# A change to a kernel

A Trainium2 kernel in raw Bass. Each change is traced through the code before it is run; then its result is given, and at the end why.

## The inputs

From the reference program:

~~~python
kernel_name = 'mk_prb_d1_jaxref_r2_8f5741'
~~~

The reference program's inputs, by name, type and shape:

~~~text
L0_attn_x: float32 [2, 4096, 512]
L0_attn_qkv_weight: float32 [1536, 512]
L0_attn_proj_weight: float32 [512, 512]
L0_attn_proj_bias: float32 [512]
L0_ffn_enc_w: float32 [512, 1024]
L0_ffn_enc_b: float32 [1024]
L0_ffn_s2c_w: float32 [1024, 64]
L0_ffn_s2c_b: float32 [64]
L0_ffn_r_w1: float32 [64, 64]
L0_ffn_r_b1: float32 [64]
L0_ffn_r_w2: float32 [64, 8]
L0_ffn_r_b2: float32 [8]
L0_ffn_e_w1: float32 [8, 64, 512]
L0_ffn_e_b1: float32 [8, 512]
L0_ffn_e_w2: float32 [8, 512, 64]
L0_ffn_e_b2: float32 [8, 64]
L0_ffn_c2s_w: float32 [64, 1024]
L0_ffn_c2s_b: float32 [1024]
L0_ffn_dec_w: float32 [1024, 512]
L0_ffn_dec_b: float32 [512]
L0_ffn_ln_g: float32 [512]
L0_ffn_ln_b: float32 [512]
~~~

## The kernel

This version passes the check below. Parts that the changes do not touch are left out, as marked.

~~~python
from contextlib import ExitStack
import concourse.bass as bass
from concourse import mybir
ALU = mybir.AluOpType
ACT = mybir.ActivationFunctionType
AX = mybir.AxisListType
F32 = mybir.dt.float32
F32R = mybir.dt.float32r
P = 128
BATCH, SEQ, DIM = 2, 4096, 512
TOK = BATCH * SEQ
BLK = 512
NB = TOK // BLK
NT = BLK // P
KC = DIM // P
HID = 1024
HC = HID // P
MOE = 64
NE = 8
EH = 512
EC = EH // P
NJ = NE * EC
HEADS, HD = 32, 16
HG = P // HD
LN_EPS = 1e-5
DEN_EPS = 1e-15
DEC_ORDER = (2, 0, 1, 3)
COLUMNS = (("enc_b", HC), ("c2s_b", HC), ("e_b1", NJ), ("r_b1", 1), ("s2c_b", 1), ("r_b2", NE))
COLS = sum(n for _, n in COLUMNS)
SMALL = P + NE + P
def wait(eng, sem, value):
    if isinstance(value, int) and value <= 0:
        return
    eng.wait_ge(sem, value)
def f32(ap):
    return ap.bitcast(F32)
class Bench:
    def __init__(self, nc, ctx, tag):
        self.nc, self.ctx, self.tag = nc, ctx, tag
    def sb(self, name, shape, dt=F32):
        return self.ctx.enter_context(self.nc.sbuf_tensor(self.tag + name, shape, dt))
    def first_use(self, name, shape):
        with self.nc.sbuf_tensor(self.tag + name, shape, F32) as t:
            return t
    def psum(self, name):
        return self.ctx.enter_context(self.nc.psum_tensor(self.tag + name, [P, 512], F32))
    def sem(self, name):
        return self.ctx.enter_context(self.nc.semaphore(self.tag + name))
def pass3(pe, out, w_hi, w_lo, x_hi, x_lo, start, stop):
    pe.matmul(out, w_hi, x_hi, start=start, stop=False)
    pe.matmul(out, w_lo, x_hi, start=False, stop=False)
    return pe.matmul(out, w_hi, x_lo, start=False, stop=stop)
class Branch:
    def __init__(self, nc, b, d):
        self.out = b.sb("out", [P, NT, DIM])
        self.gain = b.sb("ln_g", [P, DIM])
        self.half_down = b.sb("half_down", [P, NT])
        self.st, self.mv = b.sb("st2", [P, NT, 6]), b.sb("mv2", [P, NT, 2])
        self.ve, self.rs = b.sb("ve2", [P, NT]), b.sb("rs2", [P, NT])
        self.eps4, self.held = b.sb("eps4", [P, NT]), b.sb("held", [P, NT])
        self.dram = d["ffn"]
        self.dec_out, self.fstat, self.fmv, self.fve, self.frs, self.fnorm, self.scaled, self.stored = (
            b.sem(n) for n in ("dec_out", "fstat", "fmv", "fve", "frs", "fnorm", "scaled", "out_stored"))
    def hold(self, dve, k, sem, value):
        dve.wait_ge(sem, value)
        dve.memset(self.held[:, k:k + 1], 0.0)
    def stats_dve(self, dve, blk, k):
        dve.wait_ge(self.dec_out, blk * NT + DEC_ORDER.index(k) + 1)
        dve.bn_stats(self.st[:, k, :], self.out[:, k, :]).then_inc(self.fstat, 1)
        if k == NT - 1:
            self.hold(dve, 1, self.fstat, blk * NT + NT)
            for t in range(NT):
                dve.bn_aggr(self.mv[:, t, :], self.st[:, t, :]).then_inc(self.fmv, 1)
    def stats_pool(self, pool, blk):
        pool.wait_ge(self.fmv, blk * NT + NT)
        wait(pool, self.fnorm, blk * NT)
        pool.tensor_tensor(self.ve[:, :], self.mv[:, :, 1], self.eps4[:, :], ALU.add).then_inc(self.fve, 1)
        pool.wait_ge(self.fve, blk + 1)
        pool.tensor_tensor(self.rs[:, :], self.ve[:, :], self.half_down[:, :], ALU.pow).then_inc(self.frs, 1)
    def norm_dve(self, dve, blk, k):
        dve.wait_ge(self.frs, blk + 1)
        dve.wait_ge(self.fmv, blk * NT + NT)
        dve.tensor_scalar(self.out[:, k, :], self.out[:, k, :], self.mv[:, k, 0:1], self.rs[:, k:k + 1],
                          ALU.subtract, ALU.mult).then_inc(self.fnorm, 1)
    def scale_pool(self, pool, blk, k):
        pool.wait_ge(self.fnorm, blk * NT + k + 1)
        pool.tensor_tensor(self.out[:, k, :], self.out[:, k, :], self.gain[:, :], ALU.mult).then_inc(self.scaled, 1)
    def store(self, sp, blk):
        sp.wait_ge(self.scaled, blk * NT + NT)
        sp.dma_start(self.dram[bass.ds(blk * NT, NT), :, :].rearrange("t p c -> p t c"), self.out[:, :, :])\
            .then_inc(self.stored, 16)
def ffn_weights(b, branch):
    w = {}
    w["e1_raw"] = b.first_use("e1_raw", [P, NE * EH])
    w["e1"] = b.sb("e1", [P, NE * EH], F32R)
    w["enc_h"] = b.sb("enc_h", [P, KC, HID], F32R)
    w["enc_raw"] = b.first_use("enc_raw", [P, KC, HID])
    w["enc_l"] = b.sb("enc_l", [P, KC, HID], F32R)
    w["dec_h"] = b.sb("dec_h", [P, HC, DIM], F32R)
    w["dec_raw"] = b.first_use("dec_raw", [P, HC, DIM])
    w["dec_l"] = b.sb("dec_l", [P, HC, DIM], F32R)
    w["s2c_h"] = b.sb("s2c_h", [P, HC, P], F32R)
    w["s2c_raw"] = b.first_use("s2c_raw", [P, HC, P])
    w["s2c_l"] = b.sb("s2c_l", [P, HC, P], F32R)
    w["e2"] = b.sb("e2", [P, NJ, P], F32R)
    w["c2s_raw"] = b.first_use("c2s_raw", [P, HID])
    w["c2s"] = b.sb("c2s", [P, HID], F32R)
    w["r1"] = b.sb("r1", [P, P], F32R)
    w["r2"] = b.sb("r2", [P, NE], F32R)
    w["b2h"], w["b2l"] = b.sb("b2h", [2 * NE, P], F32R), b.sb("b2l", [2 * NE, P], F32R)
    w["twice"] = b.sb("twice", [P, P], F32R)
    w["pick"] = b.sb("pick", [2 * NE, NE], F32R)
    w["ident"] = b.sb("ident", [P, P], F32)
    w["ones"] = b.sb("ones", [P, 2], F32R)
# ... lines 115 to 129 left out
def load_x(sp, d, w, blk):
    sp.dma_start(w["x"][:, :, :], d["x"][bass.ds(blk * NT, NT), :, :].rearrange("t p c -> p t c"))\
        .then_inc(w["x_in"], 16)
def ffn_constants(nc, d, w):
    with ExitStack() as ctx:
# ... lines 135 to 143 left out
        def _(sp):
            load_x(sp, d, w, 0)
            sp.wait_ge(w["x_in"], 16)
            for c in range(KC):
                sp.dma_start(w["enc_raw"][:, c, :], d["enc_w"][:, c * HID:(c + 1) * HID]).then_inc(w["enc_in"][c], 16)
            sp.dma_start(w["s2c_raw"][:, :, :], d["s2c_w"][:, :].rearrange("p (c n) -> p c n", c=HC))\
                .then_inc(w["s2c_in"], 16)
# ... lines 151 to 156 left out
            def diagonal(t, base):
                nonlocal n
                wait(pool, drawn, n)
                pool.affine_select(out=t, in_=t, compare_op=ALU.not_equal, fill=1.0, base=base,
                                   pattern=[[-1, t.shape[1]]], channel_multiplier=1).then_inc(drawn, 1)
                n += 1
# ... lines 163 to 170 left out
        def _(dve):
# ... lines 172 to 184 left out
            dve.tensor_copy(w["pick_bias"][:, :], pbf[:, :]).then_inc(const_copied, 1)
            dve.tensor_copy(w["ones"][:, :], onesf[:, :]).then_inc(const_copied, 1)
            dve.wait_ge(small_in, 16)
            dve.tensor_copy(w["r1"][:, :], r_w1).then_inc(const_copied, 1)
# ... lines 189 to 197 left out
            dve.tensor_scalar(w["enc_b"], w["enc_b"], 0.5, None, ALU.mult).then_inc(const_copied, 1)
            dve.tensor_scalar(w["c2s_b"], w["c2s_b"], 0.5, None, ALU.mult).then_inc(const_copied, 1)
            dve.wait_ge(drawn, 6)
            dve.tensor_copy(w["twice"][:, :], twicef[:, :]).then_inc(const_copied, 1)
            dve.tensor_copy(w["pick"][:, :], pickf[:, :]).then_inc(const_copied, 1)
            dve.wait_ge(const_copied, 12)
AHEAD = ("enc_part", "enc", "s2c", "cont")
TWO_AHEAD = ("load_x", "ln_stats", "ln_norm", "turn", "xt", "xsplit")
BEHIND = ("dec_end", "fin_stats", "fin_norm")
LAG = 4
def ffn_steps():
    at = {}
    def put(j, *steps):
        at.setdefault(j, []).extend(steps)
    for q in range(4):
# ... lines 213 to 231 left out
    steps = [("load_x", 0), ("dec_end", 2), ("rt1", 0), ("e1", 0), ("dec_end", 0), ("e1", 1), ("enc_part", 0),
             ("enc_part", 1), ("e1", 2), ("enc_part", 2), ("e1", 3), ("enc_part", 3), ("logits", 0), ("enc", 0)]
# ... lines 234 to 237 left out
        steps += at.get(j, [])
    parts = HC * KC
    steps += [("enc_part", parts - 3), ("acc", 0), ("enc_part", parts - 2), ("s2c", HC - 2), ("turn", 0), ("xt", 0),
              ("turn", 1), ("dup", 0), ("enc_part", parts - 1), ("xt", 1), ("turn", 2), ("xsplit", 0), ("c2s", 0),
              ("enc", HC - 1), ("dec_bias", 0), ("dec_bias", 1), ("dec_bias", 3), ("turn", 3), ("c2s", 1), ("xt", 2),
              ("dec_bias", 2), ("xsplit", 1)]
    behind_dec = {0: [("s2c", HC - 1), ("xt", 3), ("xsplit", 2)], 1: [("xsplit", 3)], 2: [("cont", 0)]}
    for k in range(HC):
        steps.append(("dec", k))
        if k + 2 < HC:
            steps.append(("c2s", k + 2))
        steps += behind_dec.get(k, [])
    for name, number in (("enc_part", parts), ("enc", HC), ("s2c", HC), ("e1", NJ), ("dec_end", NT)):
        assert [k for n, k in steps if n == name] == ([2, 0, 1, 3] if name == "dec_end" else list(range(number)))
    return steps
SPLITS = ([("enc", c) for c in range(KC)] + [("s2c", 0)] + [("e1", q) for q in range(4)] + [("e2", q) for q in range(2)]
          + [("c2s", 0)] + [("dec", q) for q in range(4)])
def ffn_prologue_steps():
    def norm(i):
        return [("ln_stats", t, i) for t in range(NT)] + [("ln_norm", t, i) for t in range(NT)]
    def turns(i, *between):
        steps = []
        for c in range(KC):
            steps += [("turn", c, i), ("xt", c, i)] + [(*b, i) for b in between[c:c + 1]] + [("xsplit", c, i)]
        return steps
    def splits(*names):
        return [("split_w", n, -1) for n, (name, _) in enumerate(SPLITS) if name in names]
    enc, s2c, e1, e2, c2s, dec = (splits(name) for name in ("enc", "s2c", "e1", "e2", "c2s", "dec"))
    stats, normed = norm(-1)[:NT], norm(-1)[NT:]
    steps = norm(-2) + turns(-2, *[s[:2] for s in enc]) + [("load_x", 0, -1), ("load_rest", 0, -1)]
    behind = [s2c + e1[0:1], e1[1:3], e1[3:4] + [("s2c_sum", 0, -1)], stats + e2[0:1], normed + e2[1:2], c2s + dec[0:1],
              dec[1:3], dec[3:4]]
    for m in range(HC):
        steps += [("enc_part", m * KC + c, -1) for c in range(KC)] + [("enc", m, -1)] + behind[m]
        if m >= 2:
            steps.append(("s2c", m - 2, -1))
    return steps + [("s2c", HC - 2, -1)] + turns(-1) + [("s2c", HC - 1, -1), ("cont", 0, -1), ("dec_sum", 0, -1)]
def run_ffn(nc, d, w, branch, ahead):
    with ExitStack() as ctx:
        b = Bench(nc, ctx, "f_")
        x = w["x"]
        xt = b.sb("xt", [P, 2, BLK])
        xh, xl = b.sb("xh", [P, KC, BLK], F32R), b.sb("xl", [P, KC, BLK], F32R)
        sp_t, sph, spl = b.sb("sp_t", [P, 2, BLK]), b.sb("sph", [P, 2, BLK], F32R), b.sb("spl", [P, 2, BLK], F32R)
# ... lines 282 to 284 left out
        cont, conth, contl = b.sb("cont", [P, BLK]), b.sb("conth", [P, BLK], F32R), b.sb("contl", [P, BLK], F32R)
# ... lines 286 to 290 left out
        ve, rs = b.sb("ve", [P, NT]), b.sb("rs", [P, NT])
        lg, lgm, ex = b.sb("lg", [P, NT, NE]), b.sb("lgm", [P, NT, NE]), b.sb("ex", [P, NT, NE])
        top, left = b.sb("top", [P, NT, NE]), b.sb("left", [P, NT, 2 * NE])
        picked, comb = b.sb("picked", [P, NT, NE]), b.sb("comb", [P, NT, NE])
        comb_r = b.sb("comb_r", [P, NT, NE], F32R)
        s4 = b.sb("s4", [P, 5, NT])
        eps, eps4 = b.sb("eps", [P, NT]), branch.eps4
        bE, bD = [b.psum(f"E{i}") for i in range(2)], [b.psum(f"D{i}") for i in range(4)]
        bS, bG = b.psum("S"), b.psum("G")
        bX = [bD[0], bD[1], bG]
        sem = b.sem
        x_in, out_stored, dec_out = w["x_in"], branch.stored, branch.dec_out
        w_in = {("enc", c): w["enc_in"][c] for c in range(KC)}
        w_in[("s2c", 0)] = w["s2c_in"]
        for name, q in SPLITS:
            if (name, q) not in w_in:
                w_in[(name, q)] = sem(f"{name}_in{q}")
        dec_b_in, wh_out, wl_out, summed, biased = (sem(n) for n in (
            "dec_b_in", "wh_out", "wl_out", "summed", "biased"))
        xt_stored = [sem("xt_stored0"), sem("xt_stored1")]
        turned, enc_done, s2c_done, rt1_done, logits_done = (sem(n) for n in (
            "turned", "enc_done", "s2c_done", "rt1_done", "logits_done"))
        combt_done, spread_done, e1_done, e2_done, dup_done, c2s_done, dec_done = (sem(n) for n in (
            "combt_done", "spread_done", "e1_done", "e2_done", "dup_done", "c2s_done", "dec_done"))
        xt_out, sp_out, rate_out, cont_out, rh_out, exp_out = (sem(n) for n in (
# ... lines 316 to 322 left out
        rhh_out, rhl_out, route, z_out, acch_out, accl_out, moel_out = (sem(n) for n in (
            "rhh_out", "rhl_out", "route", "z_out", "acch_out", "accl_out", "moel_out"))
        last_out = sem("last_out")
        xeps = sem("xeps")
        xve, xrs, acc_out = sem("xve"), sem("xrs"), sem("acc_out")
        def split_of(name, q):
            if name == "enc":
                return w["enc_raw"][:, q, :], w["enc_h"][:, q, :], w["enc_l"][:, q, :]
            if name == "s2c":
                return w["s2c_raw"][:, :, :], w["s2c_h"][:, :, :], w["s2c_l"][:, :, :]
            if name == "e2":
                s = slice(q * NJ // 2, (q + 1) * NJ // 2)
                return e2_raw[:, s, :], w["e2"][:, s, 0:MOE], w["e2"][:, s, MOE:P]
            if name == "dec":
                s = slice(2 * q, 2 * q + 2)
                return w["dec_raw"][:, s, :], w["dec_h"][:, s, :], w["dec_l"][:, s, :]
            s = slice(q * 1024, (q + 1) * 1024)
            return w[name + "_raw"][:, s], w[name][:, s]
        def rounded(n):
            s = slice(n % 2 * 2, n % 2 * 2 + 2)
            return hidh[MOE:P, s, :].rearrange("p a b -> p (a b)")
        steps = ffn_steps()
# ... lines 345 to 380 left out
        def first(i):
            return isinstance(i, int) and i < 0
        def enc_bank(m, i):
            return bD[2 + m % 2] if first(i) else bD[2]
        DEC = HC - 1 + NT
        @block.sync
        def _(sp):
            def load(name, q, source):
                sp.dma_start(split_of(name, q)[0], source).then_inc(w_in[(name, q)], 16)
            def columns(name, q, n):
                return d[name][:, q * n:(q + 1) * n]
            def store_xt(blk, c):
                sp.wait_ge(xt_out, blk * KC + c + 1)
                sp.dma_start(d["xt"][:, bass.ds(blk * KC * BLK + c * BLK, BLK)],
                             xt[:, c % 2, :]).then_inc(xt_stored[c % 2], 16)
            def step(name, k, i, e):
                if name == "load_x":
                    sp.wait_ge(turned, (i + 2) * KC)
                    load_x(sp, d, w, i + 2)
                if name == "load_rest":
                    for q in range(2):
                        load("e2", q, columns("e_w2", q, 1024).rearrange("p (j n) -> p j n", n=MOE))
                    load("c2s", 0, d["c2s_w"][:, :])
                    sp.dma_start(comb_b[:, 0, :], d["dec_b"][:, :]).then_inc(dec_b_in, 16)
                    for q in range(4):
                        load("dec", q, columns("dec_w", q, 1024).rearrange("p (c n) -> p c n", n=DIM))
# ... lines 407 to 410 left out
                if name == "e1" and k == NJ - 1 and isinstance(i, int) and i == NB - 1:
                    sp.wait_ge(enc_done, NB * HC)
                    for h in range(2):
                        sp.wait_ge(xt_stored[h], 16 * NB * KC // 2)
                    sp.dma_start(ahead["xt"][:, 0:KC * BLK], d["xt"][:, 0:KC * BLK]).then_inc(ahead["xt_in"][0], 16)
                    sp.wait_ge(e1_done, NB * NJ)
                    for h in range(2):
                        sp.dma_start(ahead["wkv"][h], d["wkv"][h]).then_inc(ahead["wkv_in"][h], 16)
# ... lines 419 to 426 left out
        def _(pe):
            def take_e(e):
                bank, had = e
                if had is not None:
                    name, k, i = had
                    if name == "turn":
                        pe.wait_ge(xt_out, (i + 2) * KC + k + 1)
                    else:
                        pe.wait_ge(hid_out, i * NJ + k + 1)
                return bE[bank]
            def step(name, k, i, e):
# ... lines 438 to 444 left out
                elif name == "enc_part":
                    blk = i + 1
                    m, c = divmod(k, KC)
                    if m == 0:
                        pe.wait_ge(xl_out, blk * KC + c + 1)
                        if first(i):
                            pe.wait_ge(wl_out, c + 1)
                    bank = enc_bank(m, i)
                    if c == 0:
                        wait(pe, sp_out, blk * HC + m - (1 if first(i) else 0))
                        if m == 0:
                            wait(pe, dec_out, (i - 1) * NT + 1)
                    s = slice(m * P, (m + 1) * P)
                    mm = pass3(pe, bank[:, :], w["enc_h"][:, c, s], w["enc_l"][:, c, s], xh[:, c, :], xl[:, c, :],
                               c == 0, c == KC - 1)
                    if c == KC - 1:
                        mm.then_inc(enc_done, 1)
                elif name == "s2c_sum":
                    pe.wait_ge(wl_out, SPLITS.index(("s2c", 0)) + 1)
                    for c in range(HC):
                        pe.matmul(bG[:, 0:2], w["s2c_h"][:, c, :], w["ones"][:, 0:2], start=(c == 0), stop=False)
                        m = pe.matmul(bG[:, 0:2], w["s2c_l"][:, c, :], w["ones"][:, 0:2], start=False,
                                      stop=(c == HC - 1))
                    m.then_inc(summed, 1)
                elif name == "dec_sum":
                    pe.wait_ge(wl_out, len(SPLITS))
                    pe.wait_ge(cont_out, 1)
                    for c in range(HC):
                        pe.matmul(bS[:, :], w["ones"][:, 0:1].broadcast_to([P, P]), w["dec_h"][:, c, :], start=(c == 0), stop=False)
                        m = pe.matmul(bS[:, :], w["ones"][:, 0:1].broadcast_to([P, P]), w["dec_l"][:, c, :], start=False,
                                      stop=(c == HC - 1))
                    m.then_inc(summed, 1)
                elif name == "s2c":
                    blk = i + 1
                    if k == 0 and isinstance(i, int) and i == 0:
                        pe.wait_ge(biased, 2)
                    pe.wait_ge(spl_out, blk * HC + k + 1)
                    if k == 0:
                        wait(pe, cont_out, blk)
                    pass3(pe, bS[:, :], w["s2c_h"][:, k, :], w["s2c_l"][:, k, :], sph[:, k % 2, :], spl[:, k % 2, :],
                          k == 0, k == HC - 1).then_inc(s2c_done, 1)
                elif name == "rt1":
                    pe.wait_ge(contl_out, i + 1)
                    wait(pe, rate_out, i * HC)
                    pe.matmul(bG[:, :], w["r1"][:, :], conth[:, :], start=True, stop=False)
                    pe.matmul(bG[:, :], w["r1"][:, :], contl[:, :], start=False, stop=True).then_inc(rt1_done, 1)
                elif name == "logits":
                    pe.wait_ge(rhl_out, i + 1)
                    for t in range(NT):
                        s = slice(t * P, (t + 1) * P)
# ... lines 495 to 502 left out
                elif name == "spread":
# ... lines 504 to 508 left out
                    pe.matmul(bD[3][:, :], w["pick"][:, k:k + 1].broadcast_to([2 * NE, P]), w["rows"][0:2 * NE, :],
                              start=True, stop=True).then_inc(spread_done, 1)
                elif name == "e1":
                    bank = take_e(e)
                    s = slice(k * P, (k + 1) * P)
                    pe.matmul(bank[:, :], w["e1"][:, s], conth[:, :], start=True, stop=False)
                    pe.matmul(bank[:, :], w["e1"][:, s], contl[:, :], start=False, stop=True).then_inc(e1_done, 1)
                elif name == "e2":
                    expert, q = divmod(k, EC)
                    pe.wait_ge(hidl_out, i * NJ + k + 1)
                    if q == 0 and expert < 2:
                        wait(pe, dec_out, (i - 1) * NT + expert + 2)
# ... lines 521 to 535 left out
                elif name == "c2s":
# ... lines 537 to 540 left out
                    pe.matmul(bG[:, :], w["c2s"][:, s], midh[:, :], start=True, stop=False)
                    pe.matmul(bG[:, :], w["c2s"][:, s], midl[:, :], start=False, stop=True).then_inc(c2s_done, 1)
                elif name == "dec_bias":
                    if k == 0:
                        if isinstance(i, int) and i == 0:
                            pe.wait_ge(biased, 4)
                        pe.wait_ge(z_out, i * NE + NE)
                    elif k == 2 and not (isinstance(i, int) and i == NB - 1):
# ... lines 549 to 566 left out
        def _(act):
            def step(name, k, i, e):
                if name == "split_w":
                    act.wait_ge(w_in[SPLITS[k]], 16)
                    raw, hi, *lo = split_of(*SPLITS[k])
                    if lo:
                        act.activation(hi, raw, ACT.Copy).then_inc(wh_out, 1)
                    else:
                        wait(act, wl_out, k - 1)
                        act.activation(rounded(k), raw[MOE:P, :], ACT.Copy)
                        act.activation(hi[0:MOE, :], raw[0:MOE, :], ACT.Copy).then_inc(wh_out, 1)
                elif name == "dec_sum":
                    act.wait_ge(wl_out, len(SPLITS))
                elif name == "xt":
                    blk = i + 2
                    n = blk * KC + k
                    act.wait_ge(turned, n + 1)
                    if not (isinstance(n, int) and n < 2):
                        act.wait_ge(xl_out, n - 1)
                        act.wait_ge(xt_stored[k % 2], (blk * KC // 2 + k // 2) * 16)
                    act.activation(xt[:, k % 2, :], bE[e[0]][:, :], ACT.Copy).then_inc(xt_out, 1)
                elif name == "enc":
                    n = (i + 1) * HC + k
                    act.wait_ge(enc_done, n + 1)
                    wait(act, spl_out, n - 1)
                    act.activation(sp_t[:, k % 2, :], enc_bank(k, i)[:, :], ACT.Tanh,
                                   bias=w["enc_b"][:, k:k + 1], scale=0.5).then_inc(sp_out, 1)
                    act.wait_ge(sp_out, n + 1)
                    wait(act, s2c_done, n - 1)
                    act.activation(sph[:, k % 2, :], sp_t[:, k % 2, :], ACT.Copy).then_inc(sph_out, 1)
                elif name == "cont":
                    blk = i + 1
                    act.wait_ge(s2c_done, blk * HC + HC)
                    if first(i):
                        act.wait_ge(biased, 1)
                    wait(act, rhl_out, blk)
                    act.activation(cont[:, :], bS[:, :], ACT.Identity, bias=w["s2c_b"], scale=0.5)\
                        .then_inc(cont_out, 1)
                elif name == "rt1":
                    act.wait_ge(rt1_done, i + 1)
                    act.wait_ge(contl_out, i + 1)
                    act.activation(cont[:, :], bG[:, :], ACT.Relu, bias=w["r_b1"]).then_inc(rh_out, 1)
                elif name == "route" and k == 0:
                    act.wait_ge(route, i * 16 + 3)
                    act.activation(ex[:, :, :], lgm[:, :, :], ACT.Exp).then_inc(exp_out, 1)
                elif name == "comb_t":
                    act.wait_ge(combt_done, i + 1)
                    if isinstance(i, int) and i == 0:
                        act.wait_ge(biased, 4)
                    wait(act, dup_done, i)
                    act.activation(w["rows"][0:2 * NE, :], bG[0:2 * NE, :], ACT.Copy).then_inc(combrow_out, 1)
                elif name == "spread":
                    n = i * NE + k
                    act.wait_ge(spread_done, n + 1)
                    wait(act, z_out, n - 1)
                    act.activation(comb_b[:, k % 2, :], bD[3][:, :], ACT.Copy).then_inc(combb_out, 1)
                elif name == "e1":
                    n = i * NJ + k
                    act.wait_ge(e1_done, n + 1)
                    if k >= 2:
                        act.wait_ge(hidl_out, n - 1)
# ... lines 628 to 631 left out
                    if k % 2:
# ... lines 633 to 635 left out
                        else:
                            wait(act, dec_done, i * DEC)
                        act.activation(hidh[:, k % 4, :], hid[:, k % 2, :], ACT.Copy).then_inc(hidh_act, 1)
                elif name == "dup":
                    act.wait_ge(dup_done, i + 1)
                    act.activation(midh[:, :], bG[:, :], ACT.Copy).then_inc(moeh_out, 1)
                elif name == "c2s":
                    n = i * HC + k
# ... lines 644 to 646 left out
                    else:
                        act.wait_ge(hidl_out, i * NJ + NJ - 1 + k)
                        if k % 2:
                            act.wait_ge(hidh_act, i * (NJ // 2) + NJ // 2)
                    act.activation(hid[:, k % 2, :], bG[:, :], ACT.Tanh, bias=w["c2s_b"][:, k:k + 1], scale=0.5)\
                        .then_inc(rate_out, 1)
# ... lines 653 to 661 left out
        def _(dve):
            def hold(k, sem, value):
                branch.hold(dve, k, sem, value)
            def split(src, hi, lo, hi_sem, lo_sem, n):
                dve.tensor_copy(hi, src).then_inc(hi_sem, 1)
                dve.wait_ge(hi_sem, n)
                dve.tensor_tensor(lo, src, f32(hi), ALU.subtract).then_inc(lo_sem, 1)
            def step(name, k, i, e):
                if name == "split_w":
                    dve.wait_ge(wh_out, k + 1)
                    raw, hi, *lo = split_of(*SPLITS[k])
                    if lo:
                        dve.tensor_tensor(lo[0], raw, f32(hi), ALU.subtract).then_inc(wl_out, 1)
                    else:
                        dve.tensor_tensor(hi[MOE:P, :], raw[MOE:P, :], f32(rounded(k)), ALU.subtract)\
                            .then_inc(wl_out, 1)
                elif name == "s2c_sum":
                    dve.wait_ge(summed, 1)
                    dve.scalar_tensor_tensor(out=w["s2c_b"], in0=bG[:, 0:1], scalar=0.5, in1=w["s2c_b"],
                                             op0=ALU.mult, op1=ALU.add).then_inc(biased, 1)
                elif name == "dec_sum":
                    dve.wait_ge(summed, 2)
                    dve.wait_ge(dec_b_in, 16)
                    dve.scalar_tensor_tensor(out=z[:, 0, :], in0=comb_b[:, 0, :], scalar=2.0, in1=bS[:, :],
                                             op0=ALU.mult, op1=ALU.add).then_inc(biased, 1)
                    dve.wait_ge(biased, 2)
                    dve.tensor_copy(w["rows"][64:P, :], z[64:P, 0, :]).then_inc(biased, 1)
                    dve.wait_ge(biased, 3)
                    dve.tensor_tensor(w["rows"][96:P, :], z[96:P, 0, :], f32(w["rows"][96:P, :]),
                                      ALU.subtract).then_inc(biased, 1)
                elif name == "ln_stats":
                    blk = i + 2
# ... lines 694 to 711 left out
                elif name == "enc":
                    n = (i + 1) * HC + k
                    dve.wait_ge(sph_out, n + 1)
                    wait(dve, s2c_done, n - 1)
                    dve.tensor_tensor(spl[:, k % 2, :], sp_t[:, k % 2, :], f32(sph[:, k % 2, :]), ALU.subtract)\
                        .then_inc(spl_out, 1)
                elif name == "cont":
                    blk = i + 1
                    dve.wait_ge(cont_out, blk + 1)
                    wait(dve, e1_done, blk * NJ)
                    split(cont[:, :], conth[:, :], contl[:, :], conth_out, contl_out, blk + 1)
                elif name == "rt1":
                    dve.wait_ge(rh_out, i + 1)
                    wait(dve, c2s_done, i * HC)
                    split(cont[:, :], midh[:, :], midl[:, :], rhh_out, rhl_out, i + 1)
                elif name == "route":
                    r = i * 16
                    wide = [P, NT, NE]
                    def over(q):
                        return s4[:, q, :].unsqueeze(2).broadcast_to(wide)
                    def after(n, ins):
                        ins.then_inc(route, 1)
                        dve.wait_ge(route, r + n)
# ... lines 735 to 768 left out
                elif name == "e1":
# ... lines 770 to 774 left out
                    if k % 2:
                        dve.wait_ge(hidh_act, i * (NJ // 2) + k // 2 + 1)
                    else:
                        dve.wait_ge(hid_out, n + 1)
                        dve.tensor_copy(hidh[:, k % 4, :], hid[:, k % 2, :]).then_inc(hidh_dve, 1)
                        dve.wait_ge(hidh_dve, i * (NJ // 2) + k // 2 + 1)
                    dve.tensor_tensor(hidl[:, k % 4, :], hid[:, k % 2, :], f32(hidh[:, k % 4, :]), ALU.subtract)\
                        .then_inc(hidl_out, 1)
                elif name == "z":
                    e = k
                    dve.wait_ge(e2_done, i * NJ + e * EC + EC)
                    dve.wait_ge(combb_out, i * NE + e + 1)
                    if e == 0:
# ... lines 788 to 800 left out
                elif name == "dup":
                    dve.wait_ge(moeh_out, i + 1)
                    dve.tensor_tensor(midl[:, :], bG[:, :], f32(midh[:, :]), ALU.subtract).then_inc(moel_out, 1)
                elif name == "c2s":
                    n = i * HC + k
# ... lines 806 to 839 left out
VW = 2 * P + 2
# ... lines 841 to 844 left out
    def then(ins):
        nonlocal done
        done += 1
        ins.then_inc(kv["closed"], 1)
        dve.wait_ge(kv["closed"], done)
# ... lines 850 to 863 left out
def run_keyvalue(nc, d, kv, att, branch, ahead):
    with ExitStack() as ctx:
# ... lines 866 to 869 left out
        xt = [ahead["xt"][:, i * KC * BLK:(i + 1) * KC * BLK].rearrange("p (c n) -> p c n", c=KC) for i in range(2)]
# ... lines 871 to 883 left out
        wh_out, wl_out, consts, ready = (b.sem(n) for n in ("wh_out", "wl_out", "consts", "ready"))
        xh_out, xl_out, k_done, v_done, vk_done = (b.sem(n) for n in ("xh_out", "xl_out", "k_done", "v_done", "vk_done"))
        kh_out, kl_out, vh_out, vl_out = (b.sem(n) for n in ("kh_out", "kl_out", "vh_out", "vl_out"))
        summed, cleared = b.sem("summed"), b.sem("cleared")
        PAIRS = NB // 2
        PER_SEQ = PAIRS // BATCH
        TP = 2 * NT
# ... lines 891 to 926 left out
            def tile(n, j):
                act.wait_ge(k_done, n + 1)
                if isinstance(n, int):
                    wait(act, vk_done, n - 1)
                else:
                    act.wait_ge(vk_done, n - 1)
                act.activation(kh[:, j % 2, :], bK[j % 2][:, :], ACT.Relu).then_inc(kh_out, 1)
                act.wait_ge(v_done, n + 1)
                act.activation(v[:, j % 2, :, 0:P], bV[j % 2][:, :].rearrange("p (g f) -> p g f", g=KC), ACT.Relu)\
                    .then_inc(vh_out, 1)
# ... lines 937 to 966 left out
            def outer(n, j, p):
                if isinstance(n, int) and n == 0:
                    pe.wait_ge(ready, 2)
                pe.wait_ge(kl_out, n + 1)
                pe.wait_ge(vl_out, n + 1)
                if j == 0:
                    wait(pe, summed, p * KC)
                for g in range(KC):
                    s = slice(g * P, (g + 1) * P)
                    pe.matmul(bA[g][:, 0:VW], kh[:, j % 2, s], v[:, j % 2, g, :], start=(j == 0), stop=False)
                    m = pe.matmul(bA[g][:, 0:VW], kl[:, j % 2, s], v[:, j % 2, g, :], start=False, stop=(j == TP - 1))
                m.then_inc(vk_done, 1)
            def pair(p):
                for j in range(TP + 1):
                    if j < TP:
                        if j % NT == 0 and not (j == 0 and isinstance(p, int)):
                            pe.wait_ge(xl_out, (p * 2 + j // NT + 1) * KC)
                        project(p * TP + j, j)
                    if j:
                        outer(p * TP + j - 1, j - 1, p)
# ... lines 987 to 991 left out
            def split_x(p, h, c, n):
                if c == 0:
                    dve.wait_ge(x_in[h], p * 16 + 16)
                    wait(dve, v_done, (p - 1) * TP + (h + 1) * NT)
                dve.tensor_copy(xh[h][:, c, :], xt[h][:, c, :]).then_inc(xh_out, 1)
                dve.wait_ge(xh_out, n + 1)
                dve.tensor_tensor(xl[h][:, c, :], xt[h][:, c, :], f32(xh[h][:, c, :]), ALU.subtract)\
                    .then_inc(xl_out, 1)
            def tile(n, j):
                dve.wait_ge(kh_out, n + 1)
                dve.scalar_tensor_tensor(out=kl[:, j % 2, :], in0=bK[j % 2][:, :], scalar=0.0,
                                         in1=f32(kh[:, j % 2, :]), op0=ALU.max, op1=ALU.subtract).then_inc(kl_out, 1)
                dve.wait_ge(vh_out, n + 1)
                dve.scalar_tensor_tensor(out=v[:, j % 2, :, P:2 * P],
                                         in0=bV[j % 2][:, :].rearrange("p (g f) -> p g f", g=KC), scalar=0.0,
                                         in1=f32(v[:, j % 2, :, 0:P]), op0=ALU.max, op1=ALU.subtract)\
                    .then_inc(vl_out, 1)
# ... lines 1009 to 1062 left out
        xt = att["xt"]
# ... lines 1064 to 1073 left out
        sem = b.sem
# ... lines 1075 to 1084 left out
        def blocks(eng, body):
            half = NB // BATCH
            body(0, 0, attend=False)
            body(1, 0)
            with eng.Fori(2, half) as i:
                body(i, 0)
            body(half, 0)
            with eng.Fori(half + 1, NB - 1) as i:
                body(i, 1)
            body(NB - 1, 1, more=False)
            body(NB, 1, more=False, ahead=False)
# ... lines 1096 to 1098 left out
            def load_xt(i):
                sp.dma_start(xt[:, :, :], d["xt"][:, bass.ds(i * KC * BLK, KC * BLK)]
                             .rearrange("p (c n) -> p c n", c=KC)).then_inc(xt_in, 16)
            def load_x(j, t):
                sp.dma_start(x[:, t, :], d["x"][bass.ds(j * NT + t, 1), :, :].rearrange("t p c -> (t p) c"))\
                    .then_inc(x_in[t], 16)
            def load_f(j):
                sp.dma_start(f[:, :, :], d["ffn"][bass.ds(j * NT, NT), :, :].rearrange("t p c -> p t c"))\
                    .then_inc(f_in, 16)
# ... lines 1108 to 1144 left out
            def body(i, s, ahead=True, attend=True, more=True):
                if attend:
                    j = i - 1
                    pool.wait_ge(f_in, j * 16 + 16)
                    for t in range(NT):
                        pool.wait_ge(x_in[t], j * 16 + 16)
                        pool.tensor_tensor(x[:, t, :], x[:, t, :], f[:, t, :], ALU.add).then_inc(xf_out, 1)
                        pool.wait_ge(xf_out, j * NT + t + 1)
                        pool.tensor_tensor(x[:, t, :], x[:, t, :], bias[:, :], ALU.add).then_inc(xfb_out, 1)
# ... lines 1154 to 1156 left out
            def split_x(i):
                act.wait_ge(xt_in, i * 16 + 16)
                wait(act, q_done, i * KC)
                for c in range(KC):
                    act.activation(xh[:, c, :], xt[:, c, :], ACT.Copy).then_inc(xh_out, 1)
# ... lines 1162 to 1192 left out
            def attention(i, m, s):
                n = (i - 1) * KC + m
                pe.wait_ge(rcl_out, i)
                wait(pe, rb_out, n)
                pe.matmul(bR[:, :], fan[:, m, :], rc2[:, :], start=True, stop=True).then_inc(fan_done, 1)
                wait(pe, at_out, n - 1)
                pass3(pe, bN[m % 2][:, :], kv["numh"][s][:, m, :], kv["numl"][s][:, m, :],
                      qh[:, m, :], ql[:, m, :], True, True).then_inc(num_done, 1)
            def query(i, m):
                n = i * KC + m
                wait(pe, ql_out, n - 1)
                for c in range(KC):
                    if m == 0:
                        pe.wait_ge(xl_out, i * KC + c + 1)
                    o = slice(m * P, (m + 1) * P)
                    k = pass3(pe, bQ[m % 2][:, :], wqh[:, c, o], wql[:, c, o], xh[:, c, :], xl[:, c, :],
                              c == 0, c == KC - 1)
                k.then_inc(q_done, 1)
            def denominators(i, s):
                if isinstance(i, int) and i == NB // BATCH:
                    s = 1
                pe.wait_ge(ql_out, i * KC + KC)
                wait(pe, dsum_out, i)
                if isinstance(i, int) and i == 0:
                    pe.wait_ge(kv["closed"], BATCH * (6 + 2 * KC))
                for g in range(KC):
                    pe.matmul(bDen[:, :], kv["den"][s][:, g, :], qh[:, g, :], start=(g == 0), stop=False)
                    k = pe.matmul(bDen[:, :], kv["den"][s][:, g, :], ql[:, g, :], start=False, stop=(g == KC - 1))
                k.then_inc(den_done, 1)
# ... lines 1222 to 1248 left out
            def split_x(i, c):
                dve.wait_ge(xh_out, i * KC + c + 1)
                dve.tensor_tensor(xl[:, c, :], xt[:, c, :], f32(xh[:, c, :]), ALU.subtract).then_inc(xl_out, 1)
            def out_tile(i, t):
                j = i - 1
                dve.wait_ge(proj_done, j * NT + t + 1)
                dve.wait_ge(xfb_out, j * NT + t + 1)
                wait(dve, stored[t], j * 16)
                dve.tensor_tensor(y[:, t, :], bP[t % 2][:, :], x[:, t, :], ALU.add).then_inc(y_out, 1)
            def reciprocals(i, half):
                o = slice(half * BLK // 2, (half + 1) * BLK // 2)
                dve.reciprocal(rc[:, o], dsum[:, o]).then_inc(rc_out, 1)
# ... lines 1261 to 1315 left out
def build(nc, d, out_dram):
    d = dict(d)
    d["xt"] = nc.dram_tensor("xt_scratch", [P, NB * KC * BLK], F32).ap()
    d["ffn"] = nc.dram_tensor("ffn_scratch", [TOK // P, P, DIM], F32).ap()
# ... lines 1320 to 1339 left out
               "xt": b.sb("xt", [P, KC, BLK]), "xt_in": b.sem("att_xt_in")}
        run_keyvalue(nc, d, kv, att, branch, ahead)
        run_attention(nc, d, kv, att, out_dram)
def kernel(**inputs):
# ... lines 1344 to 1346 left out
    a = {k.removeprefix("L0_ffn_").removeprefix("L0_attn_"): np.asarray(v) for k, v in inputs.items()}
    def chunked(m):
        c = m.shape[0] // P
        return m.reshape(c, P, -1).transpose(1, 0, 2).reshape(P, -1)
    def every(v):
        return np.broadcast_to(v.reshape(1, -1), (P, v.size))
    def twice(m):
        return np.concatenate([m, m], axis=0)
    qkv_t = a["qkv_weight"].T
# ... lines 1356 to 1360 left out
        "s2c_b": twice(a["s2c_b"].reshape(MOE, 1)),
        "r_b2": every(a["r_b2"]),
    }
    host = {
        "x": a["x"].reshape(TOK // P, P, DIM),
        "enc_w": chunked(a["enc_w"]),
        "s2c_w": np.concatenate([chunked(a["s2c_w"]).reshape(P, HC, MOE)] * 2, axis=2).reshape(P, HC * P),
        "e_w1": twice(a["e_w1"].transpose(1, 0, 2).reshape(MOE, NE * EH)),
        "e_w2": chunked(a["e_w2"].reshape(NE * EH, MOE)),
        "c2s_w": twice(a["c2s_w"]),
        "dec_w": chunked(a["dec_w"]),
        "small": np.concatenate([twice(np.concatenate([a["r_w1"], a["r_w1"]], axis=1)), twice(a["r_w2"]),
                                 np.tile(np.concatenate([a["e_b2"], a["e_b2"]], axis=1), (P // NE, 1))], axis=1),
# ... lines 1374 to 1382 left out
    for name, v in host.items():
        v = np.ascontiguousarray(v)
        arrays[f"in_{name}"] = v
        d[name] = nc.dram_tensor(f"in_{name}", v.shape, mybir.dt.from_np(v.dtype), kind="ExternalInput").ap()
    out = nc.dram_tensor("out_y", (TOK // P, P, DIM), F32, kind="ExternalOutput").ap()
# ... lines 1388 to 1391 left out
~~~

## The check

Each version is built for the chip and then run in the instruction-level simulator with its race detector on. The run must end, and the outputs must be finite and agree with the reference within bounds. A version can fail by a data race, a semaphore race, a deadlock, NaN or inf, wrong values, a read of memory that it has not written, or a refusal by the build. The simulator fills memory that was never written with NaN and refuses most reads of bytes that still belong to an earlier tile.

## Change 1, to the kernel above

~~~diff
--- before.py
+++ after.py
@@ -99,9 +99,8 @@
     w["dec_h"] = b.sb("dec_h", [P, HC, DIM], F32R)
     w["dec_raw"] = b.first_use("dec_raw", [P, HC, DIM])
     w["dec_l"] = b.sb("dec_l", [P, HC, DIM], F32R)
-    w["s2c_h"] = b.sb("s2c_h", [P, HC, P], F32R)
-    w["s2c_raw"] = b.first_use("s2c_raw", [P, HC, P])
-    w["s2c_l"] = b.sb("s2c_l", [P, HC, P], F32R)
+    w["s2c_raw"] = b.sb("s2c_raw", [P, HC, MOE])
+    w["s2c"] = b.sb("s2c", [P, HC, P], F32R)
     w["e2"] = b.sb("e2", [P, NJ, P], F32R)
     w["c2s_raw"] = b.first_use("c2s_raw", [P, HID])
     w["c2s"] = b.sb("c2s", [P, HID], F32R)
@@ -201,7 +200,7 @@
             dve.tensor_copy(w["twice"][:, :], twicef[:, :]).then_inc(const_copied, 1)
             dve.tensor_copy(w["pick"][:, :], pickf[:, :]).then_inc(const_copied, 1)
             dve.wait_ge(const_copied, 12)
-AHEAD = ("enc_part", "enc", "s2c", "cont")
+AHEAD = ("enc_part", "enc", "s2c", "part", "join", "cont")
 TWO_AHEAD = ("load_x", "ln_stats", "ln_norm", "turn", "xt", "xsplit")
 BEHIND = ("dec_end", "fin_stats", "fin_norm")
 LAG = 4
@@ -241,14 +240,15 @@
               ("turn", 1), ("dup", 0), ("enc_part", parts - 1), ("xt", 1), ("turn", 2), ("xsplit", 0), ("c2s", 0),
               ("enc", HC - 1), ("dec_bias", 0), ("dec_bias", 1), ("dec_bias", 3), ("turn", 3), ("c2s", 1), ("xt", 2),
               ("dec_bias", 2), ("xsplit", 1)]
-    behind_dec = {0: [("s2c", HC - 1), ("xt", 3), ("xsplit", 2)], 1: [("xsplit", 3)], 2: [("cont", 0)]}
+    behind_dec = {0: [("s2c", HC - 1), ("xt", 3), ("xsplit", 2)], 1: [("part", 0), ("xsplit", 3)], 3: [("join", 0)],
+                  4: [("cont", 0)]}
     for k in range(HC):
         steps.append(("dec", k))
         if k + 2 < HC:
             steps.append(("c2s", k + 2))
         steps += behind_dec.get(k, [])
     for name, number in (("enc_part", parts), ("enc", HC), ("s2c", HC), ("e1", NJ), ("dec_end", NT)):
-        assert [k for n, k in steps if n == name] == ([2, 0, 1, 3] if name == "dec_end" else list(range(number)))
+        assert [k for n, k in steps if n == name] == (list(DEC_ORDER) if name == "dec_end" else list(range(number)))
     return steps
 SPLITS = ([("enc", c) for c in range(KC)] + [("s2c", 0)] + [("e1", q) for q in range(4)] + [("e2", q) for q in range(2)]
           + [("c2s", 0)] + [("dec", q) for q in range(4)])
@@ -265,13 +265,15 @@
     enc, s2c, e1, e2, c2s, dec = (splits(name) for name in ("enc", "s2c", "e1", "e2", "c2s", "dec"))
     stats, normed = norm(-1)[:NT], norm(-1)[NT:]
     steps = norm(-2) + turns(-2, *[s[:2] for s in enc]) + [("load_x", 0, -1), ("load_rest", 0, -1)]
-    behind = [s2c + e1[0:1], e1[1:3], e1[3:4] + [("s2c_sum", 0, -1)], stats + e2[0:1], normed + e2[1:2], c2s + dec[0:1],
+    behind = [s2c + e1[0:1], e1[1:2] + [("s2c_sum", 0, -1)], e1[2:4], stats + e2[0:1], normed + e2[1:2], c2s + dec[0:1],
               dec[1:3], dec[3:4]]
     for m in range(HC):
-        steps += [("enc_part", m * KC + c, -1) for c in range(KC)] + [("enc", m, -1)] + behind[m]
+        steps += [("enc_part", m * KC + c, -1) for c in range(KC)] + [("enc", m, -1)]
         if m >= 2:
             steps.append(("s2c", m - 2, -1))
-    return steps + [("s2c", HC - 2, -1)] + turns(-1) + [("s2c", HC - 1, -1), ("cont", 0, -1), ("dec_sum", 0, -1)]
+        steps += behind[m]
+    return steps + [("s2c", HC - 2, -1)] + turns(-1) + [("s2c", HC - 1, -1), ("part", 0, -1), ("join", 0, -1), ("cont", 0, -1),
+                                                ("dec_sum", 0, -1)]
 def run_ffn(nc, d, w, branch, ahead):
     with ExitStack() as ctx:
         b = Bench(nc, ctx, "f_")
@@ -294,6 +296,7 @@
         picked, comb = b.sb("picked", [P, NT, NE]), b.sb("comb", [P, NT, NE])
         comb_r = b.sb("comb_r", [P, NT, NE], F32R)
         s4 = b.sb("s4", [P, 5, NT])
+        sumh, suml = b.sb("sumh", [P, 2], F32R), b.sb("suml", [P, 2], F32R)
         eps, eps4 = b.sb("eps", [P, NT]), branch.eps4
         bE, bD = [b.psum(f"E{i}") for i in range(2)], [b.psum(f"D{i}") for i in range(4)]
         bS, bG = b.psum("S"), b.psum("G")
@@ -305,8 +308,10 @@
         for name, q in SPLITS:
             if (name, q) not in w_in:
                 w_in[(name, q)] = sem(f"{name}_in{q}")
-        dec_b_in, wh_out, wl_out, summed, biased = (sem(n) for n in (
-            "dec_b_in", "wh_out", "wl_out", "summed", "biased"))
+        dec_b_in, wh_out, wl_out, summed, biased, sumh_out, suml_out = (sem(n) for n in (
+            "dec_b_in", "wh_out", "wl_out", "summed", "biased", "sumh_out", "suml_out"))
+        part_out, parth_out, partl_out, join_done = (sem(n) for n in (
+            "part_out", "parth_out", "partl_out", "join_done"))
         xt_stored = [sem("xt_stored0"), sem("xt_stored1")]
         turned, enc_done, s2c_done, rt1_done, logits_done = (sem(n) for n in (
             "turned", "enc_done", "s2c_done", "rt1_done", "logits_done"))
@@ -329,7 +334,7 @@
             if name == "enc":
                 return w["enc_raw"][:, q, :], w["enc_h"][:, q, :], w["enc_l"][:, q, :]
             if name == "s2c":
-                return w["s2c_raw"][:, :, :], w["s2c_h"][:, :, :], w["s2c_l"][:, :, :]
+                return w["s2c_raw"][:, :, :], w["s2c"][:, :, 0:MOE], w["s2c"][:, :, MOE:P]
             if name == "e2":
                 s = slice(q * NJ // 2, (q + 1) * NJ // 2)
                 return e2_raw[:, s, :], w["e2"][:, s, 0:MOE], w["e2"][:, s, MOE:P]
@@ -462,10 +467,12 @@
                 elif name == "s2c_sum":
                     pe.wait_ge(wl_out, SPLITS.index(("s2c", 0)) + 1)
                     for c in range(HC):
-                        pe.matmul(bG[:, 0:2], w["s2c_h"][:, c, :], w["ones"][:, 0:2], start=(c == 0), stop=False)
-                        m = pe.matmul(bG[:, 0:2], w["s2c_l"][:, c, :], w["ones"][:, 0:2], start=False,
+                        m = pe.matmul(bG[:, 0:2], w["s2c"][:, c, :], w["ones"][:, 0:2], start=(c == 0),
                                       stop=(c == HC - 1))
                     m.then_inc(summed, 1)
+                    pe.wait_ge(suml_out, 1)
+                    pe.matmul(bG[:, 2:4], w["twice"][:, :], sumh[:, :], start=True, stop=False)
+                    pe.matmul(bG[:, 2:4], w["twice"][:, :], suml[:, :], start=False, stop=True).then_inc(summed, 1)
                 elif name == "dec_sum":
                     pe.wait_ge(wl_out, len(SPLITS))
                     pe.wait_ge(cont_out, 1)
@@ -474,6 +481,10 @@
                         m = pe.matmul(bS[:, :], w["ones"][:, 0:1].broadcast_to([P, P]), w["dec_l"][:, c, :], start=False,
                                       stop=(c == HC - 1))
                     m.then_inc(summed, 1)
+                elif name == "join":
+                    pe.wait_ge(partl_out, i + 2)
+                    pe.matmul(bS[:, :], w["twice"][:, :], conth[:, :], start=True, stop=False)
+                    pe.matmul(bS[:, :], w["twice"][:, :], contl[:, :], start=False, stop=True).then_inc(join_done, 1)
                 elif name == "s2c":
                     blk = i + 1
                     if k == 0 and isinstance(i, int) and i == 0:
@@ -481,8 +492,9 @@
                     pe.wait_ge(spl_out, blk * HC + k + 1)
                     if k == 0:
                         wait(pe, cont_out, blk)
-                    pass3(pe, bS[:, :], w["s2c_h"][:, k, :], w["s2c_l"][:, k, :], sph[:, k % 2, :], spl[:, k % 2, :],
-                          k == 0, k == HC - 1).then_inc(s2c_done, 1)
+                    pe.matmul(bS[:, :], w["s2c"][:, k, :], sph[:, k % 2, :], start=(k == 0), stop=False)
+                    pe.matmul(bS[:, :], w["s2c"][:, k, :], spl[:, k % 2, :], start=False, stop=(k == HC - 1))\
+                        .then_inc(s2c_done, 1)
                 elif name == "rt1":
                     pe.wait_ge(contl_out, i + 1)
                     wait(pe, rate_out, i * HC)
@@ -594,12 +606,16 @@
                     act.wait_ge(sp_out, n + 1)
                     wait(act, s2c_done, n - 1)
                     act.activation(sph[:, k % 2, :], sp_t[:, k % 2, :], ACT.Copy).then_inc(sph_out, 1)
+                elif name == "part":
+                    blk = i + 1
+                    act.wait_ge(s2c_done, blk * HC + HC)
+                    wait(act, rhl_out, blk)
+                    act.activation(cont[:, :], bS[:, :], ACT.Copy).then_inc(part_out, 1)
                 elif name == "cont":
                     blk = i + 1
-                    act.wait_ge(s2c_done, blk * HC + HC)
+                    act.wait_ge(join_done, blk + 1)
                     if first(i):
                         act.wait_ge(biased, 1)
-                    wait(act, rhl_out, blk)
                     act.activation(cont[:, :], bS[:, :], ACT.Identity, bias=w["s2c_b"], scale=0.5)\
                         .then_inc(cont_out, 1)
                 elif name == "rt1":
@@ -677,10 +693,12 @@
                             .then_inc(wl_out, 1)
                 elif name == "s2c_sum":
                     dve.wait_ge(summed, 1)
-                    dve.scalar_tensor_tensor(out=w["s2c_b"], in0=bG[:, 0:1], scalar=0.5, in1=w["s2c_b"],
+                    split(bG[:, 0:2], sumh[:, :], suml[:, :], sumh_out, suml_out, 1)
+                    dve.wait_ge(summed, 2)
+                    dve.scalar_tensor_tensor(out=w["s2c_b"], in0=bG[:, 2:3], scalar=0.5, in1=w["s2c_b"],
                                              op0=ALU.mult, op1=ALU.add).then_inc(biased, 1)
                 elif name == "dec_sum":
-                    dve.wait_ge(summed, 2)
+                    dve.wait_ge(summed, 3)
                     dve.wait_ge(dec_b_in, 16)
                     dve.scalar_tensor_tensor(out=z[:, 0, :], in0=comb_b[:, 0, :], scalar=2.0, in1=bS[:, :],
                                              op0=ALU.mult, op1=ALU.add).then_inc(biased, 1)
@@ -715,10 +733,14 @@
                     wait(dve, s2c_done, n - 1)
                     dve.tensor_tensor(spl[:, k % 2, :], sp_t[:, k % 2, :], f32(sph[:, k % 2, :]), ALU.subtract)\
                         .then_inc(spl_out, 1)
+                elif name == "part":
+                    blk = i + 1
+                    dve.wait_ge(part_out, blk + 1)
+                    wait(dve, e1_done, blk * NJ)
+                    split(cont[:, :], conth[:, :], contl[:, :], parth_out, partl_out, blk + 1)
                 elif name == "cont":
                     blk = i + 1
                     dve.wait_ge(cont_out, blk + 1)
-                    wait(dve, e1_done, blk * NJ)
                     split(cont[:, :], conth[:, :], contl[:, :], conth_out, contl_out, blk + 1)
                 elif name == "rt1":
                     dve.wait_ge(rh_out, i + 1)
@@ -1364,7 +1386,7 @@
     host = {
         "x": a["x"].reshape(TOK // P, P, DIM),
         "enc_w": chunked(a["enc_w"]),
-        "s2c_w": np.concatenate([chunked(a["s2c_w"]).reshape(P, HC, MOE)] * 2, axis=2).reshape(P, HC * P),
+        "s2c_w": chunked(a["s2c_w"]),
         "e_w1": twice(a["e_w1"].transpose(1, 0, 2).reshape(MOE, NE * EH)),
         "e_w2": chunked(a["e_w2"].reshape(NE * EH, MOE)),
         "c2s_w": twice(a["c2s_w"]),
~~~

### Trace

1. The diff, hunk by hunk.
 - `ffn_weights`: `s2c_h`, `s2c_raw`, `s2c_l` become `s2c_raw` [P, 8, 64] and `s2c` [P, 8, 128] F32R.
 - `AHEAD` gains `part` and `join`.
 - `ffn_steps`: `part` goes behind dec 1, `join` behind dec 3, `cont` moves from dec 2 to dec 4. The assert now uses `list(DEC_ORDER)`.
 - `ffn_prologue_steps`: `s2c_sum` moves to `behind[1]`, `behind[m]` follows s2c, and `part`, `join` come before `cont`.
 - `run_ffn`: new `sumh`, `suml` [P, 2] and six semaphores.
 - `split_of("s2c")` writes two column halves.
 - PE: s2c_sum is repacked and joined in `bG[:, 2:4]`; new `join` on bS; s2c uses two matmuls.
 - ACT: new `part`; `cont` waits on `join_done`.
 - DVE: s2c_sum splits the sum; dec_sum waits for 3; new `part`; `cont` loses its e1_done wait.
 - Host `s2c_w` is no longer doubled.

2. Memory. The old group took 4 KiB for `s2c_h` and 4 KiB for `s2c_l`, with `s2c_raw` underneath the latter. The new one takes 8*64*4 = 2 KiB plus 4 KiB. The two tiny tiles add 16 bytes before padding, so space shrinks. The later `c2s_raw` still comes directly before `c2s`, both 4 KiB, so that in-place pairing survives the shift. `s2c_raw` is now a held tile and aliases nothing that this diff adds.

3. Load shape. `chunked` of the 1024 by 64 weight gives [128, 512]. The printed DMA rearranges with `c=HC`, giving [128, 8, 64], equal to `s2c_raw[:, :, :]`. ACT writes hi to `w["s2c"][:, :, 0:MOE]`, and DVE writes raw minus hi to `MOE:P`. Both are [128, 8, 64]. The two-element branch `hi, *lo` is taken. PE waits `wl_out` 5, which the s2c split (index 4) supplies, so all 128 columns are written.

4. Arithmetic. The stationary `w["s2c"][:, k, :]` yields rows 0-63 = hi.T x and rows 64-127 = lo.T x. Two moving passes, `sph` and `spl`, give both products. Does the join really sum both halves into both halves? It needs `twice` to hold ones at p = m and p = m ± 64. Its drawing is partly left out; the name, the `diagonal` helper and the same hi|lo packing of `w["e2"]`, with a `dup` step after it, agree with that. The constants finish at `wait_ge(const_copied, 12)` in the earlier block. After the join, bS holds the full sum on 128 rows, which matches `s2c_b` from `twice(...)`. The old code used three products; the new one has four, so accuracy there is no worse. The intermediate is itself split into two F32R parts before multiplication by exact ones, so only the rounding of the residual is added.

5. s2c_sum, by values. PE writes `bG[:, 0:2]` over c = 0..7, with start only at c = 0, and summed becomes 1. DVE waits for 1, copies to `sumh`, waits sumh_out 1, subtracts to `suml`, and suml_out becomes 1. PE waits for that, so its new write to bG cannot meet either DVE read. Does `start=True` on `bG[:, 2:4]` spoil the first group? The Trainium skill's PSUM page says it clears bits of the whole bank in the written quadrants, not data; the first group is finished and already read. summed becomes 2, and DVE reads `bG[:, 2:3]` and raises biased to 1. Each DVE instruction has one PSUM input. All operands are full 128 partitions.

6. Could s2c_sum deadlock in its new place? PE order: enc parts of m = 0, of m = 1, s2c_sum, parts of m = 2, s2c 0. DVE order: enc 0, splits 4 and 5, enc 1, split 6, s2c_sum. Enc 1 needs enc_done 2 and spl_out 0, with s2c_done 0; split 6 needs wh_out 7, and ACT's wait for it is wl_out 5. None needs a PE step after s2c_sum. The chain closes.

7. Moved s2c. At m = 2 PE does s2c 0 with spl_out 1. ACT enc 2 needs s2c_done 1, which comes right after part group 2. At m = 3 the bank wait is sp_out 2. At m = 7, s2c 5 follows; then s2c 6, turns, s2c 7. The s2c_done total is 8.

8. Prologue tail. ACT `part` waits s2c_done 8 and copies bS into `cont`; part_out is 1. DVE `part` waits for 1, splits, and partl_out is 1. PE `join` waits `i + 2` = 1 and writes bS after ACT's read, ordered through part_out and partl_out. join_done is 1. ACT `cont` waits `blk + 1` = 1 and biased 1, then overwrites `cont`; DVE's reads of it precede partl_out, which precedes the join. DVE `cont` waits cont_out 1 and overwrites `conth`, `contl`; the join's reads precede join_done, which precedes cont_out. PE dec_sum waits cont_out 1, so bS is free. summed becomes 3, and DVE waits for exactly 3. The later biased values remain 2, 3, 4.

9. Main loop, i = 0, blk = 1. `part`: s2c_done 16, rhl_out 1. The latter protects `cont` from DVE's rt1 reads. DVE `part`: part_out 2, e1_done 16*... NJ is 8*4 = 32, so e1_done 32, all e1 of block 0. Was removing e1_done from `cont` harmful? `part` on the same DVE queue has already waited for it, before the first overwrite. rt1 of the block came earlier on PE, whose matmuls complete in order. Join waits partl_out 2; cont waits join_done 2 and leaves cont_out 2. Middle i = 7: partl_out 9, join_done 9. Last producing trip i = 14: 16 and 16. At i = 15 `AHEAD` marks both new names; the filter in the walk is left out, but naming them in that tuple beside s2c and cont is what it reads.

10. The next s2c k = 0 waits cont_out blk, so it cannot overwrite bS before ACT reads the joined value. Between s2c 7 (dec 0) and cont (dec 4) the printed PE steps touch bS only in `join`. The bodies of e2, dup and dec are partly left out.

11. Loop deadlock. PE: dec 1, c2s 3, dec 2, c2s 4, dec 3, c2s 5, join, dec 4, c2s 6. ACT and DVE take `part` after c2s 3 and `cont` after c2s 6. Join depends on `part`, listed earlier; `cont` depends on join, also earlier. No new wait points forward. The next iteration's rt1 waits contl_out i + 1, still raised only by `cont`, so the intermediate `contl` cannot release it early; `part` uses parth_out and partl_out.

12. Semaphores. part_out, parth_out, partl_out and join_done gain one per block; sumh_out and suml_out one each. Each has a single producing engine. Six more names against the 256 of the core is slight, though the full count is not formable.

13. Weighing. No fault follows from the printed lines. The riskiest access is the double use of `cont`, `conth`, `contl` and bS within a block; `pe.wait_ge(partl_out, i + 2)` with `act.wait_ge(join_done, blk + 1)` closes it. What remains is any hidden user of the old names and the contents of `twice`. The forecast is a pass.

Verdict before the run: it passes the check (chance of passing: 87 in 100).

### Result

The version passed the check.

## Why change 1 passed

A near version failed with a data race:

~~~text
RaceCondition: Single-core race (core 0)
READ(w_s2c) without proper synchronization with prior op WRITE(w_s2c) which is Activation instruction #11, but this READ is only synchronized with Activation instructions through #10.
Prior Instruction I-2659 : ACT Activation wait:S[w_s2c_in]>=16 out=[dt.float32r@w_s2c_set:[[1024, 128], [128, 8], [1, 64]]] in=[dt.float32@w_s2c_raw_set:[[512, 128], [1, 512]], 0, 1, 0] func=ActivationFunctionType.Copy  update:S[f_wh_out]++1
[cut]
~~~

From that version to this one:

~~~diff
--- before.py
+++ after.py
@@ -266,5 +266,5 @@
     stats, normed = norm(-1)[:NT], norm(-1)[NT:]
     steps = norm(-2) + turns(-2, *[s[:2] for s in enc]) + [("load_x", 0, -1), ("load_rest", 0, -1)]
-    behind = [s2c + e1[0:1], e1[1:3], e1[3:4] + [("s2c_sum", 0, -1)], stats + e2[0:1], normed + e2[1:2], c2s + dec[0:1],
+    behind = [s2c + e1[0:1], e1[1:2] + [("s2c_sum", 0, -1)], e1[2:4], stats + e2[0:1], normed + e2[1:2], c2s + dec[0:1],
               dec[1:3], dec[3:4]]
     for m in range(HC):
~~~

PE's `s2c` step has no wait on the weight split. It waits for `spl_out`, and `spl_out` 1 reaches back only to ACT's `enc` 0. By the printed steps ACT has issued ten instructions by then: four `xt`, four `enc` splits, and the Tanh and Copy of `enc` 0. The `s2c` split is the eleventh.

The line that covers it is in `s2c_sum`: `pe.wait_ge(wl_out, SPLITS.index(("s2c", 0)) + 1)`, that is `wl_out` 5. DVE's fifth split itself waited for `wh_out` 5, so this wait orders both the ACT half and the DVE half before every later PE read.

The change moves `behind[m]` after `("s2c", m - 2, -1)`. With `s2c_sum` still in `behind[2]`, as in the near version, PE does `s2c` 0 first, and the message reports a read of `w_s2c` synchronized only through Activation #10, against the write #11. Here `s2c_sum` stands in `behind[1]`, before `s2c` 0 at m = 2. In the kernel before the change it was in `behind[2]`, but `behind[2]` came before that `s2c`.

The rule, that a cross-engine read needs a wait reaching its producer, comes from the message and from the Trainium skill's architecture page. A chip run of the near version is not run.

The trace in hindsight. The forecast was right. Step 3 computed `wl_out` 5, and step 6 set out the PE order "s2c_sum, parts of m = 2, s2c 0". Together they hold the protection, but the trace never joins them. Step 7 checks `s2c` 0 only through `spl_out` 1, which does not cover the weights, and step 13 names `cont`, `conth`, `contl` and bS as the riskiest access instead.

Step 4 inferred the contents of `twice` from its name and from `w["e2"]`. Step 9 inferred the filtering at i = 15 from `AHEAD`. Step 10 rested on partly omitted PE bodies. The pass settles these for the simulator's check, and also the doubt about hidden users of the old names.

To carry over. When a change reorders a step list, check for each consumer without its own wait on a producer which earlier step on its queue performs that wait, and whether that step still comes first.
